# A change to a kernel

A Trainium2 kernel in raw Bass. Each change is traced through the code before it is run; then its result is given, and at the end why.

## The inputs

The reference program's inputs, by name, type and shape:

~~~text
x: float32 [4, 256, 256]
ctx_2048: float32 [4, 256, 256]
g_xattn: float32 [2]
g_ffn: float32 [2]
L0_xattn_w: float32 [256]
L0_xattn_u: float32 [256]
L0_ffn_w_gate: float32 [1024, 256]
L0_ffn_w_up: float32 [1024, 256]
L0_ffn_w_down: float32 [256, 1024]
L1_xattn_Wq: float32 [256, 256]
L1_xattn_Wk: float32 [256, 256]
L1_xattn_Wv: float32 [256, 256]
L1_ffn_gate_w: float32 [64, 256]
L1_ffn_gu_w: float32 [64, 128, 256]
L1_ffn_dp_w: float32 [64, 256, 64]
L1_ffn_sh_gate_w: float32 [64, 256]
L1_ffn_sh_up_w: float32 [64, 256]
L1_ffn_sh_down_w: float32 [256, 64]
L1_ffn_sh_gate1_w: float32 [1, 256]
~~~

## The kernel

This version passes the check below. Parts that the changes do not touch are left out, as marked.

~~~python
from contextlib import ExitStack
import numpy as np
import concourse.bass as bass
from concourse import mybir
F32 = mybir.dt.float32
F16 = mybir.dt.float16
BF16 = mybir.dt.bfloat16
ALU = mybir.AluOpType
ACT = mybir.ActivationFunctionType
AX = mybir.AxisListType
P = 128
B, S, D = 4, 256, 256
NT = B * S
TT = NT // P
HT = TT // 2
HALF = NT // 2
DK = D // P
INNER = 1024
KI = INNER // P
HEADS, HD = 32, 8
GROUPS = HEADS // 4
E, EI = 64, 64
# ... lines 23 to 29 left out
EXP_LN = "natural_log_exp_and_others"
ACT_SCALE = 16.0
W_SCALE = 64.0
UNSCALE = 1.0 / (ACT_SCALE * W_SCALE)
SEL_VALUE = 2.0 ** -6
DOWN_UNSCALE = 1.0 / (ACT_SCALE * W_SCALE * SEL_VALUE * W_SCALE)
def bass_flamingo(nc, x_in, ctxT_in, wkv_in, g_in, ffn_in, proj_in, gate_in, gu_in, dp_in,
                  identf_in, identh_in, sel_in, selS_in, out):
    with ExitStack() as stack:
        def sb(name, shape, dt=F32):
            return stack.enter_context(nc.sbuf_tensor(name, shape, dt))
        def sem(name):
            return stack.enter_context(nc.semaphore(name))
        x = sb("x", [P, TT, D])
# ... lines 44 to 51 left out
        xn = sb("xn", [P, TT, D])
# ... lines 53 to 61 left out
        KT = sb("KT", [P, GROUPS, NT], F16)
# ... lines 63 to 66 left out
        proj = sb("proj", [P, DK, 3 * D])
        projH = sb("projH", [P, DK, 3 * D], F16)
        projL = sb("projL", [P, DK, 3 * D], F16)
        gate = sb("gate", [P, DK, E + 1])
        gateH = sb("gateH", [P, DK, E + 1], F16)
        gateL = sb("gateL", [P, DK, E + 1], F16)
        kc = sb("kc", [P, HT, D])
        sq = sb("sq", [P, 2, D])
# ... lines 75 to 89 left out
        QT = cut(regA, 0, 4096).bitcast(F16).rearrange("p (g t) -> p g t", g=GROUPS)
# ... lines 91 to 105 left out
        SHL = cut(regB, 1344, 4).bitcast(F16).rearrange("p (t e) -> p t e", t=HT)
        oat = cut(regB, 1536, 256)
        NW = 4
        PW = 2 * DK * P + D
# ... lines 110 to 112 left out
        WT = cut(regB, 8192, 512).bitcast(F16)
        ST = cut(regB, 8704, 512).bitcast(F16)
        YN = cut(regB, 0, 2048).rearrange("p (h t) -> p h t", h=DK)
        fw = cut(regB, 2048, 3072).bitcast(BF16)
        fwg = fw[:, 0:2048].rearrange("p (k n) -> p k n", k=DK)
        fwu = fw[:, 2048:4096].rearrange("p (k n) -> p k n", k=DK)
        fwd = fw[:, 4096:6144].rearrange("p (k n) -> p k n", k=KI)
        xq = cut(regB, 5120, 1024).bitcast(BF16).rearrange("p (k t) -> p k t", k=DK)
        fsg = cut(regB, 6144, 1024)
        fhp = cut(regB, 7168, 1024)
        fz = cut(regB, 8192, 1024)
        hq = cut(regB, 9216, 512).bitcast(BF16).rearrange("p (k t) -> p k t", k=KI)
# ... lines 125 to 130 left out
        sgs = sb("sgs", [P, TT])
        sus = sb("sus", [P, TT])
        tiny = sb("tiny", [P, 8])
        so = sb("so", [P, TT])
# ... lines 135 to 142 left out
        ps = stack.enter_context(nc.psum_tensor("ps", [P, 8 * 512], F32))
        def bank(i, n=1):
            return ps[:, 512 * i:512 * (i + n)]
# ... lines 146 to 159 left out
        xn_ready = sem("xn_ready")
        xn_turned = sem("xn_turned")
# ... lines 162 to 174 left out
        y_turned = sem("y_turned")
        x1_done = sem("x1_done")
        qs_ready = sem("qs_ready")
# ... lines 178 to 184 stand in the diff
        hz_turned = sem("hz_turned")
        hq_ready = sem("hq_ready")
        down_done = sem("down_done")
        x2_done = sem("x2_done")
# ... lines 189 to 192 left out
        proj_read = sem("proj_read")
# ... lines 194 to 198 left out
        qk_ready = sem("qk_ready")
        hH_ready = sem("hH_ready")
        hL_ready = sem("hL_ready")
        score_done = sem("score_done")
        prob_ready = sem("prob_ready")
# ... lines 204 to 229 left out
        CHUNKS = [(p, 0) for p in range(NW)] + [(p, 1) for p in range(NW)]
        CHUNKS += [(p, h) for p in range(NW, PAIRS - NW) for h in range(2)]
        CHUNKS += [(p, 0) for p in range(PAIRS - NW, PAIRS)] + [(p, 1) for p in range(PAIRS - NW, PAIRS)]
# ... lines 233 to 259 stand in the diff
            4: [("weigh", 1), ("turn_weights", 1)],
        }
        NG = B * GROUPS
        block = stack.enter_context(nc.Block())
        @block.sync
        def _(sp):
# ... lines 266 to 278 left out
            sp.dma_start(gate[:, :, :], gate_in).then_inc(ld_proj, 16)
            sp.wait_ge(fw_ready, 3)
            sp.dma_start(sel[:, :], sel_in).then_inc(ld_sel, 16)
            sp.wait_ge(x2_done, TT)
# ... lines 283 to 316 left out
        def _(act):
# ... lines 318 to 324 left out
            def first_root(n):
# ... lines 326 to 330 left out
                nc.scalar.activation(root[:, e % 2, 0:n], lnv[:, 0:n], ACT.Exp, scale=-0.5).then_inc(root_ready, 1)
# ... lines 332 to 337 left out
            def to_integers(m):
                act.wait_ge(ws_ready, 1)
                nc.scalar.activation(fst[m], fst[m], ACT.Identity, bias=magic[:, 0:1],
                                     scale=rws[:, m:m + 1]).then_inc(fz_ready, 1)
# ... lines 342 to 350 left out
            def reciprocal_guess(c):
# ... lines 352 to 355 left out
                nc.scalar.activation(wk["A"][:, s, :], wk["A"][:, s, :], ACT.Exp, scale=-1.0).then_inc(recip_ready, 1)
            def project(n, src):
                j = n % HT
                act.wait_ge(proj_done, n + 1)
                if n >= HT:
                    act.wait_ge(repL, n - HT + 1)
                post(nc.scalar.activation(kc[:, j, :], src[:, 0:D], ACT.Copy, scale=UNSCALE))
                if n >= 2:
                    act.wait_ge(sq_read, n - 1)
                nc.scalar.activation(sq[:, n % 2, :], src[:, 0:D], ACT.Square, scale=UNSCALE).then_inc(sq_ready, 1)
                if n < TT:
                    post(nc.scalar.activation(vaug[:, n, :, 0:HD],
                                              src[:, D:2 * D].rearrange("p (h d) -> p h d", h=HEADS),
                                              ACT.Copy, scale=UNSCALE))
                settle()
                act.wait_ge(sq_ready, n + 1)
                nc.scalar.nop().then_inc(proj_read, 1)
            def split(n):
                act.wait_ge(kn_ready, n + 1)
                if n >= 2:
                    act.wait_ge(rep_turned, n - 1)
                keys = n < TT
                dst = rep[:, n % 2, :, 0:4:2, :] if keys else rep[:, n % 2, :, 0:2, :]
                src = kc[:, n % HT, :].rearrange("p (h d) -> p h d", h=HEADS).unsqueeze(2).broadcast_to([P, HEADS, 2, HD])
                nc.scalar.copy(dst, src).then_inc(repH, 1)
            def high_halves(q, b0):
                a, b = NORM_TILES[q]
                act.wait_ge(xn_turned, q + 1)
                for k in range(DK):
                    nc.scalar.copy(hH[:, k, a * P:b * P], bank(b0 + k)[:, 0:(b - a) * P]).then_inc(hH_ready, 1)
            def tokens_to_integers(h):
                for j in range(HT):
                    t = h * HT + j
                    act.wait_ge(qs_ready, h + 1)
                    nc.scalar.activation(xn[:, t, :], xn[:, t, :], ACT.Identity,
                                         bias=magic[:, 0:1], scale=rqs[:, t:t + 1]).then_inc(xz_ready, 1)
            def turned_integers(h, b0):
                act.wait_ge(xn_turned, FFN_NORMS[h] + 1)
                for k in range(DK):
                    nc.scalar.activation(xq[:, k, h * HALF:(h + 1) * HALF], bank(b0 + k), ACT.Identity,
                                         bias=magic[:, 1:2]).then_inc(xq_ready, 1)
            def ffn_silu(t):
                act.wait_ge(gu_done, t + 1)
                if t >= 1:
                    act.wait_ge(hp_done, t)
                nc.scalar.activation(fsg, bank(2, 2), ACT.Silu, scale=sgs[:, t:t + 1]).then_inc(silu_done, 1)
            def ffn_turned(t):
                act.wait_ge(hz_turned, t + 1)
                if t >= 1:
                    act.wait_ge(down_done, t)
                nc.scalar.activation(hq[:, :, :], bank(6, 2).rearrange("p (k t) -> p k t", k=KI), ACT.Identity,
                                     bias=magic[:, 1:2]).then_inc(hq_ready, 1)
            act.wait_ge(ld_const, 80)
            nc.scalar.activation(tg[:, :], gates[:, :], ACT.Tanh).then_inc(tanh_done, 1)
            nc.scalar.preload_act_table_set(EXP_LN)
# ... lines 411 to 420 left out
            nc.scalar.activation(ctxH[:, :, :], ctxT[:, :, :], ACT.Copy, scale=ACT_SCALE).then_inc(splitH, 1)
            act.wait_ge(ld_proj, 32)
            nc.scalar.activation(projH[:, :, :], proj[:, :, :], ACT.Copy, scale=W_SCALE).then_inc(splitH, 1)
            nc.scalar.activation(gateH[:, :, :], gate[:, :, :], ACT.Copy, scale=W_SCALE).then_inc(splitH, 1)
# ... lines 425 to 429 left out
            for n in range(HT):
                project(n, bank(4 + n % 2))
# ... lines 432 to 438 left out
            for n in range(HT):
                split(n)
            for n in range(HT, TT):
                project(n, bank(4 + n % 2))
# ... lines 443 to 446 left out
            for n in range(HT, TT):
                split(n)
            exponentials(3)
            nc.scalar.preload_act_table(ACT.Silu)
            ffn_silu(0)
            ffn_silu(1)
            ffn_turned(0)
            ffn_silu(2)
            ffn_turned(1)
            nc.scalar.preload_act_table_set(EXP_LN)
            reciprocal_guess(2)
            reciprocal_guess(3)
            nc.scalar.preload_act_table(ACT.Silu)
            ffn_silu(3)
            ffn_turned(2)
            nc.scalar.preload_act_table_set(EXP_LN)
# ... lines 463 to 478 stand in the diff
                    act.wait_ge(pv_done, (u - NE) // 2 + 1)
                nc.scalar.activation(Ex[:, u % NE, :, :], bank(2 * (u % 2), 2).rearrange("p (j n) -> p j n", j=2),
                                     ACT.Exp, scale=float(HD) ** -0.5).then_inc(prob_ready, 1)
# ... lines 482 to 495 stand in the diff
                    split(i)
                elif name == "norm":
                    first_root(NORM_TILES[i][1] - NORM_TILES[i][0])
                elif name == "turn":
                    high_halves(i, b0)
                elif name == "weigh":
                    act.wait_ge(LG_ready, i + 1)
                    for j in range(HT):
                        post(nc.scalar.activation(ex[:, j, :], LG[:, j, 0:E], ACT.Exp, bias=nmx[:, j:j + 1]))
                    nc.scalar.activation(ez[:, :], LG[:, :, E], ACT.Exp, scale=-1.0).then_inc(ex_ready, 1)
                elif name == "turn_weights":
                    act.wait_ge(W_turned, i + 1)
                    post(nc.scalar.copy(WT[:, i * HALF:(i + 1) * HALF], bank(b0).bitcast(F16)[:, 0:HALF]))
                    nc.scalar.copy(ST[0:2, i * HALF:(i + 1) * HALF],
# ... lines 510 to 517 stand in the diff
            def weights_high(p):
                act.wait_ge(ld_pair[p % NW], 32 * (p // NW + 1))
                if p >= NW:
                    act.wait_ge(edown_done, LAST_USE[p - NW] + 1)
                nc.scalar.activation(mwH[:, p % NW, :], mst[:, p % NW, :], ACT.Copy, scale=W_SCALE).then_inc(mwH_ready, 1)
# ... lines 523 to 529 left out
            nc.scalar.preload_act_table(ACT.Silu)
            fetched = NW
            for c in range(NCH + 1):
                if c < NCH:
# ... lines 534 to 536 left out
                    nc.scalar.activation(sgm[:, c % 2, :], bank(4 + 2 * (c % 2)), ACT.Silu, scale=UNSCALE).then_inc(esilu_done, 1)
                if c >= 1:
                    experts_high(c - 1)
                for name, i in BESIDE_EXPERTS.get(c, ()):
                    if name in ("norm", "weigh"):
                        nc.scalar.preload_act_table_set(EXP_LN)
                    beside(name, i, 2)
                    if name in ("norm", "weigh"):
                        nc.scalar.preload_act_table(ACT.Silu)
# ... lines 546 to 556 left out
        def _(dve):
# ... lines 558 to 582 left out
            def stats(q):
                a, b = NORM_TILES[q]
                for t in range(a, b):
                    post(V.bn_stats(bn[:, t, :], x[:, t, :]))
                settle()
                for t in range(a, b):
                    post(V.bn_aggr(mv[:, t, :], bn[:, t, :]))
                settle()
                root_begin(mv[:, a:b, 1], b - a, 1.0, LN_EPS)
            def norm(q, gain):
                a, b = NORM_TILES[q]
                root_end(b - a, gain)
                if q in FORMER:
                    dve.wait_ge(xn_turned, FORMER[q] + 1)
                for t in range(a, b):
                    ins = V.tensor_scalar(xn[:, t, :], x[:, t, :], mv[:, t, 0:1], rstd[:, t - a:t - a + 1],
                                          ALU.subtract, ALU.mult)
                    if q in FFN_NORMS:
                        post(ins)
                    else:
                        ins.then_inc(xn_ready, 1)
# ... lines 604 to 645 left out
            def weight_scales():
                dve.wait_ge(abs_summed, 1)
                link(V.tensor_scalar(ws[:, 0:3], bank(7)[:, 0:3], 1.0 / (INNER * D), Q_EPS, ALU.mult, ALU.add))
                post(V.tensor_scalar(wdt[:, :], ws[:, 2:3], tg[:, 1:2], None, ALU.mult))
                V.reciprocal(rws[:, 0:3], ws[:, 0:3]).then_inc(ws_ready, 1)
            def project(n):
                j = n % HT
                dve.wait_ge(sq_ready, n + 1)
                V.tensor_reduce(ss[:, j * HEADS:(j + 1) * HEADS], sq[:, n % 2, :].rearrange("p (h d) -> p h d", h=HEADS),
                                AX.X, ALU.add).then_inc(sq_read, 1)
# ... lines 656 to 659 left out
            def rows_end(r):
                a, b = ROW_RUNS[r]
                root_end((b - a) * HEADS, 1.0)
                dve.wait_ge(proj_read, b)
                for n in range(a, b):
                    rows = kc[:, n % HT, :].rearrange("p (h d) -> p h d", h=HEADS)
                    root = rstd[:, (n - a) * HEADS:(n - a + 1) * HEADS]
                    V.tensor_tensor(rows, rows, root.unsqueeze(2).broadcast_to([P, HEADS, HD]),
                                    ALU.mult).then_inc(kn_ready, 1)
                dve.wait_ge(kn_ready, b)
            def split(n):
                keys = n < TT
                dve.wait_ge(repH, n + 1)
                R = rep[:, n % 2]
                rows = kc[:, n % HT, :].rearrange("p (h d) -> p h d", h=HEADS).unsqueeze(2).broadcast_to([P, HEADS, 2, HD])
                hi, lo = (R[:, :, 0:4:2, :], R[:, :, 1:4:2, :]) if keys else (R[:, :, 0:2, :], R[:, :, 2:4, :])
                V.tensor_tensor(lo, rows, hi, ALU.subtract).then_inc(repL, 1)
            def turn_rows(n, src):
                dve.wait_ge(rep_turned, n + 1)
                dst = KT if n < TT else QT
                t = n % TT
                V.tensor_copy(dst[:, :, t * P:(t + 1) * P],
                              src.bitcast(F16).rearrange("p (g t) -> p g t", g=GROUPS)).then_inc(qk_ready, 1)
            def low_halves(q, b0):
                a, b = NORM_TILES[q]
                for k in range(DK):
                    dve.wait_ge(hH_ready, halves_before(q) + k + 1)
                    V.tensor_tensor(hL[:, k, a * P:b * P], bank(b0 + k)[:, 0:(b - a) * P], hH[:, k, a * P:b * P],
                                    ALU.subtract).then_inc(hL_ready, 1)
            def add_y(h):
                for j in range(HT):
                    t = h * HT + j
                    dve.wait_ge(y_turned, (t | 1) + 1)
                    V.scalar_tensor_tensor(x[:, t, :], bank(j // 2)[:, (j % 2) * D:(j % 2 + 1) * D], ntg[:, 0:1],
                                           x[:, t, :], ALU.mult, ALU.add).then_inc(x1_done, 1)
                dve.wait_ge(x1_done, HT * (h + 1))
            def token_scales(h):
                settle()
                hs = slice(h * HT, (h + 1) * HT)
                link(V.tensor_reduce(amax[:, hs], xn[:, hs, :], AX.X, ALU.max, apply_absolute_value=True))
                link(V.tensor_scalar(qs[:, hs], amax[:, hs], 1.0 / 127.0, Q_EPS, ALU.mult, ALU.add))
                post(V.tensor_scalar(sus[:, hs], qs[:, hs], ws[:, 1:2], None, ALU.mult))
# ... lines 702 to 711 stand in the diff
                link(V.tensor_scalar(tiny[:, 2:3], tiny[:, 1:2], Q_EPS, None, ALU.add))
                link(V.reciprocal(tiny[:, 3:4], tiny[:, 2:3]))
                link(V.tensor_tensor(tiny[:, 4:5], tiny[:, 3:4], sus[:, t:t + 1], ALU.mult))
                post(V.tensor_tensor(so[:, t:t + 1], tiny[:, 2:3], wdt[:, :], ALU.mult))
                if t >= 1:
                    dve.wait_ge(hz_turned, t)
# ... lines 718 to 726 stand in the diff
            post(V.memset(ones[:, :], 1.0))
            post(V.memset(vaug[:, :, :, HD:HD + 1], 1.0))
            post(V.memset(st["O"][:, :, :, 0:1], NEG))
# ... lines 730 to 734 left out
            stats(0)
            dve.wait_ge(ld_x[1], 16)
            stats(1)
            norm(0, 1.0)
            norm(1, 1.0)
# ... lines 740 to 747 left out
            for i, (lo, hi, src, scale) in enumerate(((ctxL, ctxH, ctxT, ACT_SCALE), (projL, projH, proj, W_SCALE),
                                                      (gateL, gateH, gate, W_SCALE))):
                dve.wait_ge(splitH, i + 1)
                V.scalar_tensor_tensor(lo[:, :, :], src[:, :, :], scale, hi[:, :, :], ALU.mult,
# ... lines 752 to 754 left out
            for n in range(HT):
                project(n)
# ... lines 757 to 761 left out
            stats(2)
            for n in range(HT):
                split(n)
                if n >= 1:
                    turn_rows(n - 1, bank(6 + (n - 1) % 2))
            turn_rows(HT - 1, bank(6 + (HT - 1) % 2))
            norm(2, 1.0)
# ... lines 769 to 771 left out
            for n in range(HT, TT):
                project(n)
            rows_begin(1)
            rows_end(1)
            for n in range(HT, TT):
                split(n)
# ... lines 778 to 811 stand in the diff
                link(V.reciprocal(rden[:, :].unsqueeze(2), o[:, :, HD:HD + 1]))
                link(V.tensor_tensor(oat.rearrange("p (h d) -> p h d", h=HEADS), o[:, :, 0:HD],
                                     rden[:, :].unsqueeze(2).broadcast_to([P, HEADS, HD]), ALU.mult))
                V.scalar_tensor_tensor(x[:, t, :], oat, tg[:, 2:3], x[:, t, :], ALU.mult, ALU.add).then_inc(x3_done, 1)
                dve.wait_ge(x3_done, t + 1)
            def logits(h, src):
# ... lines 818 to 827 left out
            def weigh(h):
# ... lines 829 to 839 left out
                link(V.tensor_copy(SHL[:, :, 0:1], sgt[:, :].unsqueeze(2)))
                post(V.tensor_tensor(WHL[:, :, E:2 * E], Wf[:, :, :], WHL[:, :, 0:E], ALU.subtract))
                V.tensor_tensor(SHL[:, :, 1:2], sgt[:, :].unsqueeze(2), SHL[:, :, 0:1], ALU.subtract).then_inc(W_ready, 1)
# ... lines 843 to 853 stand in the diff
                elif name == "split":
                    split(i)
                elif name == "turn_rows":
                    turn_rows(i, bank(7))
                elif name == "stats":
                    stats(i)
                elif name == "norm":
                    norm(i, ACT_SCALE)
                elif name == "turn":
                    low_halves(i, b0)
                elif name == "heads_out":
                    heads_out(i, b0)
                elif name == "logits":
                    logits(i, bank(b0))
                elif name == "weigh":
                    weigh(i)
            def heads_sum(n):
                b, g = n // GROUPS, n % GROUPS
                dve.wait_ge(pv_done, n + 1)
                if b >= NO:
# ... lines 874 to 881 stand in the diff
                    beside(name, i, 6)
            def weights_low(p):
                dve.wait_ge(mwH_ready, p + 1)
                V.scalar_tensor_tensor(mwL[:, p % NW, :], mst[:, p % NW, :], W_SCALE, mwH[:, p % NW, :],
                                       ALU.mult, ALU.subtract).then_inc(mwL_ready, 1)
            for p in range(NW):
                weights_low(p)
                if p == 0:
                    heads_out(6, 2)
            fetched = NW
            for c in range(NCH + 1):
# ... lines 893 to 907 left out
                for name, i in BESIDE_EXPERTS.get(c, ()):
                    beside(name, i, 2)
# ... lines 910 to 912 left out
            for t in range(TT):
                dve.wait_ge(acc_turned, t + 1)
                V.scalar_tensor_tensor(x[:, t, :], bank(4 + t % 4)[:, 0:D], tgd[:, 0:1], x[:, t, :],
                                       ALU.mult, ALU.add).then_inc(out_ready, 1)
        @block.tensor
        def _(pe):
            T = nc.tensor
            def turn_norm(q, b0):
                a, b = NORM_TILES[q]
                for t in range(a, b):
                    if q in FFN_NORMS:
                        pe.wait_ge(xz_ready, t + 1)
                    else:
                        pe.wait_ge(xn_ready, normed_rows(q) + t - a + 1)
                    for k in range(DK):
                        mm = T.transpose(bank(b0 + k)[:, (t - a) * P:(t - a + 1) * P], xn[:, t, k * P:(k + 1) * P], identf[:, :])
                mm.then_inc(xn_turned, 1)
            def three_pass(out_ap, wH, wL, aH, aL):
                n = 0
                for k in range(DK):
                    for w, a in ((wH, aH), (wH, aL), (wL, aH)):
                        mm = T.matmul(out_ap, w(k), a(k), start=(n == 0), stop=(n == 3 * DK - 1))
                        n += 1
                return mm
            def project(n, dst):
                keys = n < TT
                t = n % TT
                H, L = (ctxH, ctxL) if keys else (hH, hL)
# ... lines 941 to 947 stand in the diff
                three_pass(dst[:, 0:width],
                           lambda k: H[:, k, t * P:(t + 1) * P], lambda k: L[:, k, t * P:(t + 1) * P],
                           lambda k: projH[:, k, cols], lambda k: projL[:, k, cols]).then_inc(proj_done, 1)
            def turn_rows(n, dst):
                pe.wait_ge(repL, n + 1)
                for g in range(GROUPS):
                    mm = T.transpose(dst.bitcast(F16)[:, g * P:(g + 1) * P],
                                     rep[:, n % 2, 4 * g:4 * g + 4, :, :], identh[:, :])
                mm.then_inc(rep_turned, 1)
            def turn_y(h):
                pe.wait_ge(y_ready, 2 * (h + 1))
                for j in range(HT):
                    for k in range(DK):
                        t = h * HT + j
                        mm = T.transpose(bank(j // 2)[:, (j % 2) * D + k * P:(j % 2) * D + (k + 1) * P],
                                         YN[:, k, t * P:(t + 1) * P], identf[:, :])
                    mm.then_inc(y_turned, 1)
            def widen(t, w, b0):
                for n in range(2):
                    for k in range(DK):
                        mm = T.matmul(bank(b0 + n), xq[:, k, t * P:(t + 1) * P],
                                      w[:, k, n * 512:(n + 1) * 512], start=(k == 0), stop=(k == DK - 1))
                return mm
            def gate_up(t):
                if t >= 1:
                    pe.wait_ge(silu_done, t)
                    pe.wait_ge(hp_done, t)
                widen(t, fwg, 2)
                widen(t, fwu, 4).then_inc(gu_done, 1)
            def turn_hidden(t):
                pe.wait_ge(hz_ready, t + 1)
# ... lines 979 to 988 stand in the diff
            turn_norm(1, 2)
            pe.wait_ge(const_set, 1)
            pe.wait_ge(abs_done, 3)
            T.matmul(bank(7)[:, 0:3], ones[:, :], asum[:, 0:3], start=True, stop=True).then_inc(abs_summed, 1)
            for n in range(HT):
                if n >= 2:
                    pe.wait_ge(proj_read, n - 1)
                project(n, bank(4 + n % 2))
            pe.wait_ge(kT_ready, 4)
            turn_y(0)
            pe.wait_ge(proj_read, HT - 1)
            project(HT, bank(4))
            pe.wait_ge(proj_read, HT)
            project(HT + 1, bank(5))
            pe.wait_ge(ws_ready, 1)
            for n in range(HT):
                if n >= 2:
                    pe.wait_ge(qk_ready, n - 1)
                turn_rows(n, bank(6 + n % 2))
            for n in range(HT + 2, TT):
                pe.wait_ge(proj_read, n - 1)
                project(n, bank(4 + n % 2))
            turn_norm(2, 2)
            pe.wait_ge(xq_ready, 2)
            pe.wait_ge(fw_ready, 3)
            pe.wait_ge(proj_read, TT)
            pe.wait_ge(x1_done, HT)
            gate_up(0)
            for n in range(HT, TT):
                pe.wait_ge(qk_ready, n - 1)
                turn_rows(n, bank(6 + n % 2))
            pe.wait_ge(qk_ready, TT)
            for t in range(HT):
                if t + 1 < HT:
                    gate_up(t + 1)
                if t >= 1:
                    pe.wait_ge(hq_ready, t)
# ... lines 1026 to 1052 stand in the diff
            def beside(name, i, b0):
                if name == "project":
                    take(6, (proj_read, i + 1))
                    project(i, bank(6))
# ... lines 1057 to 1077 stand in the diff
                    turn_norm(i, b0)
                elif name == "heads_out":
                    for b in (b0, b0 + 1):
                        take(b, (x3_done, i + 1))
                    pe.wait_ge(oT_ready, GROUPS * (i // 2 + 1))
                    for g in range(GROUPS):
                        mm = T.transpose(bank(b0 + g // 4)[:, (g % 4) * P:(g % 4 + 1) * P],
                                         oT[:, (i // 2) % NO, g, (i % 2) * P:(i % 2 + 1) * P], identf[:, :])
                    mm.then_inc(o_turned, 1)
                elif name == "logits":
                    take(b0, (LG_ready, i + 1))
                    pe.wait_ge(hL_ready, halves_before(7 + i) + DK)
                    for j in range(HT):
                        t = i * HT + j
                        n = 0
                        for k in range(DK):
                            for a in (hH, hL):
                                for w in (gateH, gateL):
                                    mm = T.matmul(bank(b0)[:, j * P:j * P + E + 1], a[:, k, t * P:(t + 1) * P], w[:, k, :],
                                                  start=(n == 0), stop=(n == 4 * DK - 1))
                                    n += 1
                    mm.then_inc(logit_done, 1)
                elif name == "turn_weights":
                    take(b0, (WT_ready, i + 1))
                    take(b0 + 1, (WT_ready, i + 1))
                    pe.wait_ge(W_ready, i + 1)
                    for j in range(HT):
                        T.transpose(bank(b0).bitcast(F16)[:, j * P:(j + 1) * P], WHL[:, j, :], identh[:, :])
                    for j in range(HT):
                        mm = T.transpose(bank(b0 + 1)[0:2, :].bitcast(F16)[:, j * P:(j + 1) * P], SHL[:, j, :], identh[:, :])
                    mm.then_inc(W_turned, 1)
            def scores(u):
                b, g, jp = u // 16, (u // 2) % GROUPS, u % 2
                if u >= 2:
                    pe.wait_ge(prob_ready, u - 1)
                for mt in range(2):
                    for jj in range(2):
                        r = 32 * (2 * jp + jj)
                        mm = T.matmul(bank(2 * (u % 2) + jj)[:, mt * S:(mt + 1) * S],
                                      KT[r:r + 32, g, b * S + mt * P:b * S + (mt + 1) * P],
                                      QT[r:r + 32, g, b * S:(b + 1) * S], start=True, stop=True)
                mm.then_inc(score_done, 1)
            def weighted_values(n):
                b, g = n // GROUPS, n % GROUPS
                pe.wait_ge(prob_ready, 2 * n + 2)
                if n >= 2:
                    pe.wait_ge(oT_ready, n - 1)
                for mt in range(2):
                    for j in range(4):
                        u = 2 * n + j // 2
                        mm = T.matmul(bank(4 + n % 2)[32 * j:32 * j + HD + 1, 0:S], vaug[:, 2 * b + mt, 4 * g + j, :],
                                      Ex[:, u % NE, j % 2, mt * S:(mt + 1) * S], start=(mt == 0), stop=(mt == 1),
                                      skip_group_check=True)
                mm.then_inc(pv_done, 1)
            for n in range(NG + 1):
                if n % GROUPS == 0 and n < NG:
                    pe.wait_ge(qk_ready, TT + 2 * (n // GROUPS + 1) if n >= NG // 2 else TT + HT)
# ... lines 1135 to 1142 stand in the diff
                    beside(name, i, 6)
            def experts_in(c):
                p, h = CHUNKS[c]
# ... lines 1146 to 1152 left out
                for i in range(2):
                    at = lambda k: slice((i * DK + k) * P, (i * DK + k + 1) * P)
                    mm = three_pass(bank(4 + 2 * (c % 2) + i), lambda k: mwH[:, s, at(k)], lambda k: mwL[:, s, at(k)],
                                    lambda k: hH[:, k, h * HALF:(h + 1) * HALF],
                                    lambda k: hL[:, k, h * HALF:(h + 1) * HALF])
                mm.then_inc(egu_done, 1)
            def routing_weights(c):
# ... lines 1160 to 1163 left out
                if p < PAIRS - 1:
                    mm = T.matmul(bank(4 + 2 * (c % 2)), sel[:, p * P:(p + 1) * P], WT[:, h * HALF:(h + 1) * HALF], start=True, stop=True)
                else:
                    mm = T.matmul(bank(4 + 2 * (c % 2)), selS[:, :], ST[0:2, h * HALF:(h + 1) * HALF], start=True, stop=True)
                mm.then_inc(wb_done, 1)
            def experts_out(c):
# ... lines 1170 to 1172 left out
                for k in range(DK):
                    at = slice(2 * DK * P + k * P, 2 * DK * P + (k + 1) * P)
                    for n, (w, a) in enumerate(((mwH, inH), (mwH, inL), (mwL, inH))):
                        mm = T.matmul(bank(2 * h + k), w[:, s, at], a[:, c % 2, :], start=(p == 0 and n == 0),
                                      stop=(p == PAIRS - 1 and n == 2), skip_group_check=True)
                mm.then_inc(edown_done, 1)
            pe.wait_ge(ld_sel, 16)
            pe.wait_ge(WT_ready, 1)
            pe.wait_ge(oT_ready, NG)
            beside("heads_out", 6, 2)
            for c in range(NCH + 2):
# ... lines 1184 to 1189 left out
                for name, i in BESIDE_EXPERTS.get(c, ()):
                    beside(name, i, 2)
            for t in range(TT):
# ... lines 1193 to 1196 left out
                for k in range(DK):
                    mm = T.transpose(bank(4 + t % 4)[:, k * P:(k + 1) * P], accS[:, k, t * P:(t + 1) * P], identf[:, :])
                mm.then_inc(acc_turned, 1)
def kernel(x, ctx_2048, g_xattn, g_ffn, L0_xattn_w, L0_xattn_u, L0_ffn_w_gate, L0_ffn_w_up, L0_ffn_w_down,
# ... lines 1201 to 1204 left out
    A = np.asarray
    def rows(a):
# ... lines 1207 to 1211 left out
    ffn = np.stack([rows(A(w).T).reshape(P, -1) for w in (L0_ffn_w_gate, L0_ffn_w_up, L0_ffn_w_down)], 1)
    kv = np.concatenate([A(L1_xattn_Wk), A(L1_xattn_Wv)], 0)
    proj = np.concatenate([rows(A(L1_xattn_Wq).T), rows(kv[0::2].T), rows(kv[1::2].T)], 2)
    gate = rows(np.concatenate([A(L1_ffn_gate_w), A(L1_ffn_sh_gate1_w)], 0).T)
# ... lines 1216 to 1221 left out
    dp = dp.reshape(PAIRS, 2, D, EI).transpose(1, 3, 0, 2).reshape(P, PAIRS, D)
# ... lines 1223 to 1226 left out
    arrays = {
        "x": x.reshape(NT, D),
        "ctxT": rows(A(ctx_2048).reshape(NT, D).T),
        "wkv": np.stack([A(L0_xattn_w).reshape(DK, P).T, A(L0_xattn_u).reshape(DK, P).T], 1),
# ... lines 1231 to 1233 left out
        "gate": gate,
# ... lines 1235 to 1244 left out
    args.append(nc.dram_tensor("out_0_dram", (NT, D), F32, kind="ExternalOutput").ap())
    bass_flamingo(nc, *args)
    r = _run(nc, [arrays], core_ids=[0])
    return r.results[0]["out_0_dram"].reshape(B, S, D)
~~~

## The check

Each version is built for the chip and then run in the instruction-level simulator with its race detector on. The run must end, and the outputs must be finite and agree with the reference within bounds. A version can fail by a data race, a semaphore race, a deadlock, NaN or inf, wrong values, a read of memory that it has not written, or a refusal by the build. The simulator fills memory that was never written with NaN and refuses most reads of bytes that still belong to an earlier tile.

## Change 1, to the kernel above

~~~diff
--- before.py
+++ after.py
@@ -178,7 +178,6 @@
         xz_ready = sem("xz_ready")
         xq_ready = sem("xq_ready")
         gu_done = sem("gu_done")
-        gate_done = sem("gate_done")
         silu_done = sem("silu_done")
         hp_done = sem("hp_done")
         hz_ready = sem("hz_ready")
@@ -233,27 +232,25 @@
         NCH = len(CHUNKS)
         LAST_USE = [max(c for c in range(NCH) if CHUNKS[c][0] == p) for p in range(PAIRS)]
         FIRST_DONE = max(c for c in range(NCH) if CHUNKS[c][1] == 0)
-        NORM_TILES = [(0, 4), (4, 8), (0, 4), (0, 4), (4, 8), (4, 6), (6, 8), (0, 4), (4, 8)]
-        FORMER = {2: 0, 3: 2, 4: 1, 5: 4, 6: 4, 7: 3, 8: 6}
-        FFN_NORMS = (2, 4)
-        SPLIT_NORMS = (3, 5, 6, 7, 8)
+        NORM_TILES = [(0, 4), (4, 8), (0, 4), (4, 8), (0, 4), (4, 6), (6, 8), (0, 4), (4, 8)]
+        FORMER = {2: 0, 3: 1, 4: 2, 5: 3, 6: 3, 7: 4, 8: 6}
+        FFN_NORMS = (2, 3)
+        SPLIT_NORMS = (4, 5, 6, 7, 8)
+        DOWN_BANK = (0, 1, 0, 1, 0, 0, 0, 0)
         def normed_rows(q):
             return sum(b - a for i, (a, b) in enumerate(NORM_TILES[:q]) if i not in FFN_NORMS)
         def halves_before(q):
             return DK * SPLIT_NORMS.index(q)
         ROW_RUNS = [(0, 4), (4, 8), (8, 12), (12, 14), (14, 16)]
         BESIDE = {
-            0: [("gate", 4)], 1: [("up", 4)], 2.5: [("turn_hidden", 4)], 3: [("down", 4)],
-            3.5: [("gate", 5)], 4.5: [("up", 5)], 6: [("turn_hidden", 5)], 6.5: [("down", 5), ("stats", 5)],
-            7: [("norm", 5)], 7.5: [("turn", 5)], 8.5: [("project", 12)], 9: [("project", 13), ("rows", 3)],
-            9.5: [("gate", 6)], 10: [("split", 12)], 10.5: [("up", 6), ("split", 13)],
-            12: [("turn_hidden", 6)], 12.5: [("down", 6), ("turn_rows", 12)], 13.5: [("turn_rows", 13)],
-            14: [("gate", 7)], 15: [("up", 7)], 16.5: [("turn_hidden", 7)], 17: [("down", 7), ("stats", 6)],
-            17.5: [("norm", 6)], 18: [("turn", 6)], 19: [("project", 14)], 19.5: [("project", 15)],
-            20: [("rows", 4), ("heads_out", 0)], 20.5: [("split", 14), ("split", 15)],
-            21: [("turn_rows", 14)], 21.5: [("turn_rows", 15)], 22: [("heads_out", 1)], 23: [("heads_out", 2)],
-            24: [("heads_out", 3), ("stats", 7)], 25: [("norm", 7)], 25.5: [("turn", 7)], 26.5: [("logits", 0)],
-            27: [("weigh", 0)], 28: [("turn_weights", 0)], 29: [("heads_out", 4)], 30: [("heads_out", 5)],
+            0: [("stats", 5)], 1: [("norm", 5)], 2: [("turn", 5)], 3: [("project", 12)],
+            4: [("project", 13)], 5: [("rows", 3), ("stats", 6)], 6: [("norm", 6), ("split", 12)],
+            7: [("turn_rows", 12), ("split", 13)], 8: [("turn_rows", 13)], 9: [("turn", 6)],
+            10: [("project", 14)], 11: [("project", 15)], 12: [("rows", 4)], 13: [("split", 14), ("split", 15)],
+            14: [("turn_rows", 14)], 15: [("turn_rows", 15)], 16: [("heads_out", 0)], 17: [("heads_out", 1)],
+            18: [("heads_out", 2)], 19: [("heads_out", 3)], 20: [("stats", 7)], 21: [("norm", 7)],
+            22: [("turn", 7)], 23: [("logits", 0)], 24: [("weigh", 0)], 25: [("turn_weights", 0)],
+            26: [("heads_out", 4)], 27: [("heads_out", 5)],
         }
         BESIDE_EXPERTS = {
             0: [("heads_out", 7), ("stats", 8)], 1: [("norm", 8)], 2: [("turn", 8)], 3: [("logits", 1)],
@@ -463,16 +460,29 @@
             ffn_turned(3)
             first_root(HT)
             first_root(HT)
-            high_halves(3, 2)
             tokens_to_integers(1)
-            project(TT, bank(4))
-            project(TT + 1, bank(5))
+            high_halves(4, 0)
             turned_integers(1, 6)
-            project(TT + 2, bank(4))
-            project(TT + 3, bank(5))
+            nc.scalar.preload_act_table(ACT.Silu)
+            project(TT, bank(0))
+            ffn_silu(4)
+            for n in range(TT + 1, TT + HT):
+                project(n, bank(n % 2))
+            ffn_silu(5)
+            ffn_turned(4)
+            nc.scalar.preload_act_table_set(EXP_LN)
             first_root(HT * HEADS)
-            for n in range(TT, TT + HT):
-                split(n)
+            nc.scalar.preload_act_table(ACT.Silu)
+            ffn_silu(6)
+            ffn_turned(5)
+            split(8)
+            split(9)
+            ffn_silu(7)
+            nc.scalar.preload_act_table_set(EXP_LN)
+            ffn_turned(6)
+            split(10)
+            ffn_turned(7)
+            split(11)
             def probabilities(u):
                 act.wait_ge(score_done, u + 1)
                 if u >= NE:
@@ -482,14 +492,6 @@
             def beside(name, i, b0):
                 if name == "project":
                     project(i, bank(6))
-                elif name == "gate":
-                    act.wait_ge(gate_done, i - HT + 1)
-                    act.wait_ge(hp_done, i)
-                    nc.scalar.preload_act_table(ACT.Silu)
-                    nc.scalar.activation(fsg, bank(6, 2), ACT.Silu, scale=sgs[:, i:i + 1]).then_inc(silu_done, 1)
-                    nc.scalar.preload_act_table_set(EXP_LN)
-                elif name == "turn_hidden":
-                    ffn_turned(i)
                 elif name == "rows":
                     first_root((ROW_RUNS[i][1] - ROW_RUNS[i][0]) * HEADS)
                 elif name == "split":
@@ -510,8 +512,6 @@
                                    bank(b0 + 1)[0:2, :].bitcast(F16)[:, 0:HALF]).then_inc(WT_ready, 1)
             for n in range(NG):
                 probabilities(2 * n)
-                for name, i in BESIDE.get(n - 0.5, ()):
-                    beside(name, i, 6)
                 probabilities(2 * n + 1)
                 for name, i in BESIDE.get(n, ()):
                     beside(name, i, 6)
@@ -702,10 +702,10 @@
                 post(V.tensor_scalar(sgs[:, hs], qs[:, hs], ws[:, 0:1], None, ALU.mult))
                 V.reciprocal(rqs[:, hs], qs[:, hs]).then_inc(qs_ready, 1)
                 settle()
-            def ffn_inner(t, up):
+            def ffn_inner(t):
                 dve.wait_ge(silu_done, t + 1)
                 dve.wait_ge(gu_done, t + 1)
-                V.tensor_tensor(fhp, up, fsg, ALU.mult).then_inc(hp_done, 1)
+                V.tensor_tensor(fhp, bank(4, 2), fsg, ALU.mult).then_inc(hp_done, 1)
                 dve.wait_ge(hp_done, t + 1)
                 link(V.tensor_reduce(tiny[:, 0:1], fhp, AX.X, ALU.max, apply_absolute_value=True))
                 link(V.tensor_scalar(tiny[:, 1:2], tiny[:, 0:1], sus[:, t:t + 1], 1.0 / 127.0, ALU.mult, ALU.mult))
@@ -718,9 +718,9 @@
                 V.tensor_scalar(fz, fhp, tiny[:, 4:5], MAGIC, ALU.mult, ALU.add).then_inc(hz_ready, 1)
                 settle()
                 dve.wait_ge(hz_ready, t + 1)
-            def ffn_residual(t, down):
+            def ffn_residual(t):
                 dve.wait_ge(down_done, t + 1)
-                V.scalar_tensor_tensor(x[:, t, :], down, so[:, t:t + 1], x[:, t, :],
+                V.scalar_tensor_tensor(x[:, t, :], bank(DOWN_BANK[t])[:, 0:D], so[:, t:t + 1], x[:, t, :],
                                        ALU.mult, ALU.add).then_inc(x2_done, 1)
             post(V.memset(magic[:, 0:1], MAGIC))
             post(V.memset(magic[:, 1:2], -MAGIC))
@@ -778,34 +778,47 @@
                 if n >= HT + 1:
                     turn_rows(n - 1, bank(6 + (n - 1) % 2))
             turn_rows(TT - 1, bank(6 + (TT - 1) % 2))
-            up, down = bank(4, 2), [bank(t % 2)[:, 0:D] for t in range(HT)]
-            ffn_inner(0, up)
+            ffn_inner(0)
             sums(2)
-            ffn_residual(0, down[0])
-            ffn_inner(1, up)
+            ffn_residual(0)
+            ffn_inner(1)
             sums(3)
-            ffn_residual(1, down[1])
-            ffn_inner(2, up)
+            ffn_residual(1)
+            ffn_inner(2)
             quotient(2)
             quotient(3)
-            ffn_residual(2, down[2])
-            ffn_inner(3, up)
+            ffn_residual(2)
+            ffn_inner(3)
             add_y(1)
-            ffn_residual(3, down[3])
+            stats(3)
+            ffn_residual(3)
             dve.wait_ge(x2_done, HT)
-            stats(3)
             stats(4)
-            norm(3, ACT_SCALE)
-            norm(4, 1.0)
+            norm(3, 1.0)
             token_scales(1)
-            low_halves(3, 2)
+            norm(4, ACT_SCALE)
+            low_halves(4, 0)
+            ffn_inner(4)
             for n in range(TT, TT + HT):
                 project(n)
             rows_begin(2)
+            ffn_residual(4)
+            ffn_inner(5)
             rows_end(2)
-            for n in range(TT, TT + HT):
-                split(n)
-                turn_rows(n, bank(n % 2))
+            split(8)
+            ffn_residual(5)
+            ffn_inner(6)
+            turn_rows(8, bank(1))
+            split(9)
+            ffn_residual(6)
+            ffn_inner(7)
+            turn_rows(9, bank(1))
+            split(10)
+            ffn_residual(7)
+            turn_rows(10, bank(1))
+            split(11)
+            turn_rows(11, bank(1))
+            dve.wait_ge(x2_done, TT)
             def heads_out(t, b0):
                 dve.wait_ge(o_turned, t + 1)
                 o = bank(b0, 2).rearrange("p (h e) -> p h e", e=32)
@@ -843,11 +856,6 @@
             def beside(name, i, b0):
                 if name == "project":
                     project(i)
-                elif name == "up":
-                    ffn_inner(i, bank(6, 2))
-                elif name == "down":
-                    ffn_residual(i, bank(6)[:, 0:D])
-                    dve.wait_ge(x2_done, i + 1)
                 elif name == "rows":
                     rows_begin(i)
                     rows_end(i)
@@ -874,8 +882,6 @@
                     dve.wait_ge(o_turned, 2 * (b - NO + 1))
                 V.tensor_copy(oT[:, b % NO, g, :], bank(4 + n % 2)[:, 0:S]).then_inc(oT_ready, 1)
             for n in range(NG + 1):
-                for name, i in BESIDE.get(n - 0.5, ()):
-                    beside(name, i, 6)
                 if n >= 1:
                     heads_sum(n - 1)
                 for name, i in BESIDE.get(n, ()):
@@ -941,7 +947,7 @@
                 if keys:
                     pe.wait_ge(splitL, 3)
                 else:
-                    q = 3 if t < HT else 5 + (t - HT) // 2
+                    q = 4 if t < HT else 5 + (t - HT) // 2
                     pe.wait_ge(hL_ready, halves_before(q) + DK)
                 cols = slice(D, 3 * D) if keys else slice(0, D)
                 width = 2 * D if keys else D
@@ -979,10 +985,10 @@
                 for k in range(KI):
                     mm = T.transpose(bank(6 + k // 4)[:, (k % 4) * P:(k % 4 + 1) * P], fz[:, k * P:(k + 1) * P], identf[:, :])
                 mm.then_inc(hz_turned, 1)
-            def narrow(t, dst):
+            def narrow(t):
                 pe.wait_ge(hq_ready, t + 1)
                 for k in range(KI):
-                    mm = T.matmul(dst, hq[:, k, :], fwd[:, k, :], start=(k == 0), stop=(k == KI - 1))
+                    mm = T.matmul(bank(DOWN_BANK[t])[:, 0:D], hq[:, k, :], fwd[:, k, :], start=(k == 0), stop=(k == KI - 1))
                 mm.then_inc(down_done, 1)
             pe.wait_ge(ld_const, 80)
             turn_norm(0, 0)
@@ -1026,27 +1032,41 @@
                 turn_hidden(t)
                 if t >= 2:
                     pe.wait_ge(x2_done, t - 1)
-                narrow(t, bank(t % 2)[:, 0:D])
+                if t == HT - 1:
+                    pe.wait_ge(x1_done, 2 * HT)
+                narrow(t)
                 if t == HT - 1 - 1:
                     pe.wait_ge(x2_done, HT - 1)
                     turn_y(1)
-                    pe.wait_ge(x1_done, 2 * HT)
-            pe.wait_ge(silu_done, HT)
-            turn_norm(3, 2)
-            pe.wait_ge(hp_done, HT)
-            project(TT, bank(4))
-            project(TT + 1, bank(5))
             pe.wait_ge(hq_ready, HT)
-            turn_norm(4, 6)
-            for n in range(TT + 2, TT + HT):
-                pe.wait_ge(proj_read, n - 1)
-                project(n, bank(4 + n % 2))
+            turn_norm(3, 6)
             pe.wait_ge(x2_done, HT)
+            turn_norm(4, 0)
+            pe.wait_ge(xq_ready, 4)
+            gate_up(HT)
             for n in range(TT, TT + HT):
                 if n >= TT + 2:
-                    pe.wait_ge(qk_ready, n - 1)
-                turn_rows(n, bank(n % 2))
-            reader = {6: (xq_ready, 4), 7: (xq_ready, 4), 2: (prob_ready, 2 * NG), 3: (prob_ready, 2 * NG)}
+                    pe.wait_ge(proj_read, n - 1)
+                project(n, bank(n % 2))
+            for t in range(HT, TT):
+                if t + 1 < TT:
+                    gate_up(t + 1)
+                if t == HT:
+                    pe.wait_ge(proj_read, TT + HT)
+                pe.wait_ge(hq_ready, t)
+                turn_hidden(t)
+                if t > HT:
+                    pe.wait_ge(x2_done, t)
+                narrow(t)
+                if t in (HT + 1, HT + 2):
+                    if t == HT + 2:
+                        pe.wait_ge(qk_ready, TT + 1)
+                    turn_rows(t + 3, bank(1))
+            for n in range(TT + 2, TT + 4):
+                pe.wait_ge(qk_ready, n)
+                turn_rows(n, bank(1))
+            pe.wait_ge(x2_done, TT)
+            reader = {6: (hq_ready, TT), 7: (hq_ready, TT), 2: (prob_ready, 2 * NG), 3: (prob_ready, 2 * NG)}
             def take(b, sem_value):
                 pe.wait_ge(*reader[b])
                 reader[b] = sem_value
@@ -1057,21 +1077,6 @@
                 elif name == "turn_rows":
                     take(7, (qk_ready, i + 1))
                     turn_rows(i, bank(7))
-                elif name == "gate":
-                    for b in (6, 7):
-                        take(b, (silu_done, i + 1))
-                    widen(i, fwg, 6).then_inc(gate_done, 1)
-                elif name == "up":
-                    for b in (6, 7):
-                        take(b, (hp_done, i + 1))
-                    widen(i, fwu, 6).then_inc(gu_done, 1)
-                elif name == "turn_hidden":
-                    for b in (6, 7):
-                        take(b, (hq_ready, i + 1))
-                    turn_hidden(i)
-                elif name == "down":
-                    take(6, (x2_done, i + 1))
-                    narrow(i, bank(6)[:, 0:D])
                 elif name == "turn":
                     for b in (b0, b0 + 1):
                         take(b, (hL_ready, halves_before(i) + DK))
@@ -1135,8 +1140,6 @@
                 if n < NG:
                     scores(2 * n)
                     scores(2 * n + 1)
-                for name, i in BESIDE.get(n - 0.5, ()):
-                    beside(name, i, 6)
                 if n >= 1:
                     weighted_values(n - 1)
                 for name, i in BESIDE.get(n, ()):
~~~

### Trace

1. The diff, hunk by hunk.
- Semaphore `gate_done` goes.
- `NORM_TILES`, `FORMER`, `FFN_NORMS` and `SPLIT_NORMS` swap entries 3 and 4. `DOWN_BANK` is new, and `BESIDE` has integer keys and no FFN.
- ACT: the second half's FFN (tokens 4..7) is interleaved with `project` 8..11 on banks 0/1 and `split` 8..11. The `gate`/`turn_hidden` branches and half-step keys go.
- DVE: `ffn_inner` reads `bank(4, 2)`, `ffn_residual` reads `DOWN_BANK[t]`, the order is new, and the `up`/`down` branches go.
- PE: `q = 4` in `project`, `narrow(t)`, a new middle section, and new `reader` entries for banks 6/7. The FFN branches go.

2. Constants: `TT`=8, `HT`=4, `DK`=2, `GROUPS`=8, `NG`=32. Is a removed name still used? The printed `narrow`, `ffn_inner` and `ffn_residual` calls all take one argument, and `gate_done` has no printed user left.

3. Norm numbering. PE runs `turn_norm` 0,1,2,3,4 and then 5..8 through `BESIDE` and `BESIDE_EXPERTS`, so `xn_turned` matches the indices. `normed_rows(4)` is 4+4=8, so `turn_norm(4)` waits for `xn_ready` 9..12, and DVE `norm` 0, 1 and 4 give 12. `normed_rows(6)`=14 matches norms 0,1,4,5. `FORMER[3]=1` and `FORMER[4]=2` name the last turns of tiles 4..7 and 0..3. `FORMER` 5 and 6 name 3, 7 names 4, and 8 names 6 (which follows 5). `halves_before(4)`=0, and norm 5 has 2. For tile 12, `5 + (4-4)//2`=5. The numbering is consistent.

4. End of the first half. At t=2 PE waits `x2_done` 3 before `turn_y(1)` into banks 0/1, so residuals 0..2 have been read. At t=3 it waits `x1_done` 8 before `narrow(3)` into bank 1. DVE runs `ffn_inner(3)`, `add_y(1)`, `stats(3)`, `ffn_residual(3)`. Is that a cycle? `ffn_inner(3)` needs `gu_done` 4, issued at t=2 before `turn_y(1)`, and `add_y(1)` needs only `y_turned`. `add_y` ends with `dve.wait_ge(x1_done, HT * (h + 1))`, which covers the tiles 4..7 that `stats(3)` reads. `stats(4)` follows `x2_done` 4. No cycle.

5. Turning norms 3 and 4. Banks 6/7 are free through `hq_ready` 4 and the earlier `qk_ready` 8. Banks 0/1 are free through `x2_done` 4 and `x1_done` 8. ACT does two roots, `tokens_to_integers(1)` (`qs_ready` 2, `xz_ready` to 8), `high_halves(4, 0)` (`xn_turned` 5), then `turned_integers(1, 6)` (`xn_turned` 4, `xq_ready` 4). PE waits `xq_ready` 4 only after both turns. DVE issues `norm(3)`, `token_scales(1)`, `norm(4)` before `low_halves`, and `token_scales` begins with `settle()`, closing the xn read. No circular wait appears.

6. Projects 8..11 on banks 0/1. `hL_ready` 2 is incremented after both low-half reads, which follow `hH_ready`, so banks 0 and 1 are free. Tile 10 waits `proj_read` 9 and tile 11 waits 10. ACT `project(10)` needs `sq_read` 9, hence DVE `project(8)`, which follows `ffn_inner(4)`. That needs `silu_done` 5, and ACT issues `ffn_silu(4)` right after `project(8)`. It also needs `gu_done` 5, issued by PE before the projects. It flows.

7. FFN trip t=4. `gate_up(5)` waits `silu_done` 5 and `hp_done` 5, then `proj_read` 12. `turn_hidden(4)` writes banks 6/7, last read by `turned_integers` (`xq_ready` 4, waited). `narrow(4)` writes bank 0, whose last reader, project 10, is under `proj_read` 12. Its `hq_ready` 5 comes after `ffn_silu(5)`, which needs `gu_done` 6, already issued.

8. Trip t=5. `gate_up(6)` needs `hp_done` 6. DVE passes `rows_begin(2)`, residual 4 (`down_done` 5), `ffn_inner(5)`. `narrow(5)` needs `x2_done` 5 and `hq_ready` 6; ACT gets there through `first_root` and `ffn_silu(6)` (`gu_done` 7). Then `turn_rows(8, bank(1))` needs `repL` 9: ACT `split(8)` follows `ffn_turned(5)`, and DVE `split(8)` precedes residual 5. Bank 1's last reader was project 11.

9. Trip t=6. `gate_up(7)` needs `hp_done` 7, from `ffn_inner(6)`. ACT does `split(8)`, `split(9)` (`rep_turned` 8), `ffn_silu(7)`, `ffn_turned(6)`. After `narrow(6)`, PE waits `qk_ready` 9, so DVE has emptied bank 1, and `repL` 10 from `split(9)`, issued before residual 6.

10. Trip t=7 and the tail. `narrow(7)` needs `hq_ready` 8; ACT `split(10)` before it needs `rep_turned` 9. DVE reaches residual 7 after `split(10)`, which needs `repH` 11 only. Tiles 10 and 11 wait `qk_ready` 10 and 11 for bank 1. Each wait has an earlier supplier.

11. Buffers: `fsg` is guarded by `hp_done`, `fz` by `hz_turned`, `hq` by `down_done`. `sp.wait_ge(x2_done, TT)` now passes earlier, and the loads behind it are left out. FFN reads of `fw` precede the eighth `x2_done`.

12. Into attention. Bank 0 is free by `x2_done` 8 and bank 1 by `qk_ready` 12. Banks 2..5 are free because `hz_ready` 8 follows DVE's `silu_done` and `hp_done` waits. Banks 6/7 start at `hq_ready` 8. With `GROUPS`=8, PE asks `qk_ready` 14 at n=16 and 16 at n=24; turns 13 and 15 sit at keys 8 and 15. At key 9, `turn` 6 takes bank 7 under `qk_ready` 14.

13. `BESIDE` order: project 12/13, rows 3, splits, turns; then 14/15 at 10..15, with splits 14 and 15 at key 13 needing `rep_turned` 13 and 14. `heads_out` 0..3 at 16..19 need `oT_ready` 8 and 16, met by iterations 8 and 16. `stats(7)` at 20 follows tiles 0..3; `heads_out` 4 and 5 need 24, met at iteration 24. Earlier heads only ease the `o_turned` wait.

14. Activation tables: `project` now runs Copy and Square with Silu's set loaded. The Trainium skill says cheap functions fill every set and a back-end pass loads what an activation needs. The roots follow a reload of `EXP_LN`.

15. No fault emerges from the traced orders. The riskiest new access is `turn_rows` reusing bank 1 beside the down projection; the `qk_ready` waits and `proj_read` 12 close it. A pass is forecast, with the left-out aliases as the remaining doubt.

Verdict before the run: it passes the check (chance of passing: 86 in 100).

### Result

The version passed the check.

## Why change 1 passed

A near version failed with a data race:

~~~text
PsumBankConflict: PSUM bank conflict (core 0): Activation READ(ps) and the earlier PE WRITE(ps) both use PSUM bank 0, partitions 0-31, and nothing orders them: the earlier instruction is PE instruction #264 and engine Activation is only synchronized with PE instructions through #257.
Prior Instruction I-3329 :  PE Matmult wait:S[xn_ready]>=12 out=[dt.float32@ps_set+384:[[4096, 128], [1, 128]]] in=[dt.float32@identf_set:[[128, 128], [1, 128]], dt.float32@xn_set+768:[[2048, 128], [1, 128]]] start_tensor_calc=True stop_tensor_calc=True is_transpose=True tile_size=(128, 128) tile_position=(0, 0) 
[cut]
~~~

From that version to this one:

~~~diff
--- before.py
+++ after.py
@@ -233,8 +233,8 @@
         LAST_USE = [max(c for c in range(NCH) if CHUNKS[c][0] == p) for p in range(PAIRS)]
         FIRST_DONE = max(c for c in range(NCH) if CHUNKS[c][1] == 0)
-        NORM_TILES = [(0, 4), (4, 8), (0, 4), (0, 4), (4, 8), (4, 6), (6, 8), (0, 4), (4, 8)]
-        FORMER = {2: 0, 3: 2, 4: 1, 5: 4, 6: 4, 7: 3, 8: 6}
-        FFN_NORMS = (2, 4)
-        SPLIT_NORMS = (3, 5, 6, 7, 8)
+        NORM_TILES = [(0, 4), (4, 8), (0, 4), (4, 8), (0, 4), (4, 6), (6, 8), (0, 4), (4, 8)]
+        FORMER = {2: 0, 3: 1, 4: 2, 5: 3, 6: 3, 7: 4, 8: 6}
+        FFN_NORMS = (2, 3)
+        SPLIT_NORMS = (4, 5, 6, 7, 8)
         DOWN_BANK = (0, 1, 0, 1, 0, 0, 0, 0)
         def normed_rows(q):
@@ -462,5 +462,5 @@
             first_root(HT)
             tokens_to_integers(1)
-            high_halves(3, 0)
+            high_halves(4, 0)
             turned_integers(1, 6)
             nc.scalar.preload_act_table(ACT.Silu)
@@ -791,12 +791,12 @@
             ffn_inner(3)
             add_y(1)
-            stats(4)
+            stats(3)
             ffn_residual(3)
             dve.wait_ge(x2_done, HT)
-            stats(3)
-            norm(4, 1.0)
+            stats(4)
+            norm(3, 1.0)
             token_scales(1)
-            norm(3, ACT_SCALE)
-            low_halves(3, 0)
+            norm(4, ACT_SCALE)
+            low_halves(4, 0)
             ffn_inner(4)
             for n in range(TT, TT + HT):
@@ -948,5 +948,5 @@
                     pe.wait_ge(splitL, 3)
                 else:
-                    q = 3 if t < HT else 5 + (t - HT) // 2
+                    q = 4 if t < HT else 5 + (t - HT) // 2
                     pe.wait_ge(hL_ready, halves_before(q) + DK)
                 cols = slice(D, 3 * D) if keys else slice(0, D)
@@ -1040,7 +1040,7 @@
                     turn_y(1)
             pe.wait_ge(hq_ready, HT)
-            turn_norm(4, 6)
+            turn_norm(3, 6)
             pe.wait_ge(x2_done, HT)
-            turn_norm(3, 0)
+            turn_norm(4, 0)
             pe.wait_ge(xq_ready, 4)
             gate_up(HT)
~~~

The change turns the norm of token tiles 4..7 for the FFN first, into banks 6/7, and the norm of token tiles 0..3 second, into banks 0/1. `turn_norm` adds one to `xn_turned` each time, and readers wait for index plus one. The code's rule is that the index must equal the position in PE's order. Here `turn_norm(3, 6)` gives 4 and `turn_norm(4, 0)` gives 5, and `high_halves(4, 0)` waits for 5 through `act.wait_ge(xn_turned, q + 1)`. `turned_integers(1, 6)` waits for `FFN_NORMS[1] + 1` = 4.

The near version ran the same two turns but called the first 4 and the second 3. `high_halves(3, 0)` then waited for 4, which `turn_norm(4, 6)` already supplies, so nothing held it for banks 0/1.

The message fits. Its PE write waits for `xn_ready` 12, reads `xn_set+768` (t=3, k=0) and writes columns 384..511 of bank 0: the seventh transpose of `turn_norm(3, 0)`. If only transposes are counted there, #264 being the seventh makes #257 the last of `turn_norm(4, 6)`, exactly as far as Activation was synchronized. The reader is cut from the message; it is likely the k=0 copy of `high_halves(3, 0)`.

On a chip. No chip run of this version is shown, and a pass in the simulator leaves that open.

The trace in hindsight. The forecast was right. Step 3 decided it: PE runs the turns as 0,1,2,3,4, so `xn_turned` matches the indices. Step 5 gave the two waits, 5 for `high_halves(4, 0)` and 4 for `turned_integers`. The "tokens 4..7" of step 1 are token tiles of 128 rows each. Step 15 ranks bank 1's reuse as riskiest; the near run shows the numbering was the place that breaks, and that was already closed in steps 3 and 5. Step 11 leaves the loads after `x2_done` open and step 15 the left-out aliases; the pass settles both for the simulator. Step 14 rests partly on inference.

To carry over. When a change reorders producers that share one counting semaphore and consumers wait for an index plus one, check that each index equals its producer's position in the issuing engine's order.
